# A change to a kernel

A Trainium2 kernel in raw Bass. Each change is traced through the code before it is run; then its result is given, and at the end why.

## The inputs

From the reference program:

~~~python
kernel_name = 'mk_prb_d1_jaxref_r8_79b53e'
~~~

The reference program's inputs, by name, type and shape:

~~~text
L0_attn_x: float32 [8, 256, 128]
L0_attn_norm_g: float32 [128]
L0_attn_norm_b: float32 [128]
L0_attn_Wq: float32 [128, 1024]
L0_attn_Wkv: float32 [128, 2048]
L0_attn_q_scale: float32 [64]
L0_attn_k_scale: float32 [64]
L0_attn_null_kv: float32 [16, 4, 64]
L0_attn_Wout: float32 [1024, 128]
L0_ffn_sg_w: float32 [256, 128]
L0_ffn_su_w: float32 [256, 128]
L0_ffn_sd_w: float32 [128, 256]
L0_ffn_router_w: float32 [8, 128]
L0_ffn_routing_bias: float32 [8]
L0_ffn_wg: float32 [8, 256, 128]
L0_ffn_wu: float32 [8, 256, 128]
L0_ffn_wd: float32 [8, 128, 256]
~~~

## The kernel

This version passes the check below. Parts that the changes do not touch are left out, as marked.

~~~python
from contextlib import ExitStack
import concourse.bass as bass
from concourse import mybir
F32 = mybir.dt.float32
F32R = mybir.dt.float32r
BF16 = mybir.dt.bfloat16
I32 = mybir.dt.int32
U32 = mybir.dt.uint32
ALU = mybir.AluOpType
ACT = mybir.ActivationFunctionType
AX = mybir.AxisListType
P = 128
BATCH, SEQ, DIM = 8, 256, 128
HEADS, DH, NNULL = 16, 64, 2
INNER = HEADS * DH
E, I, TOPK = 8, 256, 2
NT = BATCH * SEQ // P
TB = SEQ // P
PAIRS = HEADS // 2
K0 = NNULL + P
K1 = NNULL + SEQ
KS = K0 + K1
SIM_SCALE = 8.0
LN_EPS = 1e-5
L2_EPS2 = 1e-24
MASKED = -1e30
SLOPES = [2.0 ** (-0.5 * (h + 1)) for h in range(HEADS)]
SLOT_TILES = NT * TOPK + E - 1
SLOTS = SLOT_TILES * P
AHEAD = 5
DRAIN = 9
RX, RY, RH = 8, 4, 4
RP = 6
def build(nc, a, out):
    with ExitStack() as ctx:
        def sb(name, shape, dt=F32):
            return ctx.enter_context(nc.sbuf_tensor(name, shape, dt))
        def sem(name):
            return ctx.enter_context(nc.semaphore(name))
        bank = [ctx.enter_context(nc.psum_tensor(f"bank{i}", [P, 512], F32)) for i in range(8)]
        xg_dram = nc.dram_tensor("slot_x", [SLOTS, DIM], F32).ap()
        yg_dram = nc.dram_tensor("slot_y", [SLOTS, DIM], F32).ap()
# ... lines 43 to 56 left out
        unull = sb("unull", [96, DIM], F32R)
        wts = sb("wts", [P, NT, TOPK])
        slot = sb("slot", [P, NT, TOPK], I32)
        tile_expert = sb("tile_expert", [P, SLOT_TILES], I32)
        mhalf = sb("mhalf", [P, 64])
        rslope = sb("rslope", [P, HEADS])
        g_col, b_col = sb("g_col", [P, 1]), sb("b_col", [P, 1])
        arena_a = sb("arena_a", [P, HEADS * K1 + TB * INNER + PAIRS * SEQ])
        free_at = [0, NT * P, HEADS * K1, HEADS * K1 + NT * P]
        x_all, xc, sq0, xn1 = (arena_a[:, i:i + NT * P].rearrange("p (t d) -> p t d", d=DIM) for i in free_at)
        kT = arena_a[:, 0:PAIRS * K1].rearrange("p (c k) -> p c k", k=K1)
        qT = arena_a[:, HEADS * K1:HEADS * K1 + PAIRS * SEQ].rearrange("p (c q) -> p c q", q=SEQ)
        v = arena_a[:, HEADS * K1 + PAIRS * SEQ:HEADS * K1 + PAIRS * SEQ + TB * INNER].rearrange("p (t d) -> p t d", d=INNER)
        arena_b = sb("arena_b", [P, 11008])
        at = [0]
        def carve(n):
            at[0] += n
            return arena_b[:, at[0] - n:at[0]]
        raw_gu = carve(4 * E * P).rearrange("p (w g d) -> p w g d", w=2, d=DIM)
        raw_d = carve(E * I).rearrange("p (e i) -> p e i", i=I)
        raw_sgu = carve(4 * P).rearrange("p (w c d) -> p w c d", w=2, d=DIM)
        raw_sd = carve(I)
        raw_w = carve(3 * INNER)
        assert at[0] <= 11008
        at[0] = 0
        ktok = [carve(INNER) for _ in range(2)]
        qtok = [carve(INNER) for _ in range(2)]
        sqb = [carve(512) for _ in range(2)]
        loop_from = at[0]
        mth, mga = ([carve(I) for _ in range(2)] for _ in range(2))
        mh = [carve(I) for _ in range(RH)]
        mx_in = [carve(DIM) for _ in range(RX)]
        my = [carve(DIM) for _ in range(RY)]
        at[0] = loop_from
        sim = [carve(KS) for _ in range(2)]
        prob = carve(RP * KS).rearrange("p (h k) -> p h k", k=KS)
        th = carve(I)
        hs = carve(2 * I).rearrange("p (c q) -> p c q", q=SEQ)
        yT = carve(SEQ)
        xres = carve(TB * DIM).rearrange("p (t d) -> p t d", d=DIM)
        yg = carve(TB * TOPK * DIM).rearrange("p (t c d) -> p t c d", c=TOPK, d=DIM)
        z0, z1, z2 = (carve(TB * DIM).rearrange("p (t d) -> p t d", d=DIM) for _ in range(3))
        assert at[0] <= 11008
        probT = [sb(f"probT{i}", [P, 3 * P]) for i in range(2)]
        arena_r = sb("arena_r", [P, 2048], F32R)
        rt = [0]
        def carve_r(n):
            rt[0] += n
            return arena_r[:, rt[0] - n:rt[0]]
        xs1, xs2 = ([[carve_r(SEQ), carve_r(SEQ)]] for _ in range(2))
        mxT = [[carve_r(P), carve_r(P)] for _ in range(RH)]
        mhT = [sb(f"mhT{i}", [P, I]) for i in range(2)]
        rt[0] = 4 * SEQ
        for ring in (xs1, xs2):
            ring.append([carve_r(SEQ), carve_r(SEQ)])
        oT = [sb(f"oT{i}", [P, SEQ]) for i in range(2)]
        opair = bank[4][:, 0:SEQ]
        pnT = sb("pnT", [96, SEQ], F32R)
        pnull = sb("pnull", [P, TB, HEADS * NNULL])
        nmx = sb("nmx", [P, HEADS, TB])
        den = sb("den", [P, HEADS, TB])
        rden = sb("rden", [P, HEADS, TB])
        ssq = [sb(f"ssq{i}", [P, HEADS // 2]) for i in range(2)]
        ssm, rpow, rnorm = (sb(n, [P, 8, HEADS // 2]) for n in ("ssm", "rpow", "rnorm"))
        slot_now = sb("slot_now", [P, TB, TOPK], I32)
        w_now = sb("w_now", [P, TB, TOPK])
        rw_raw, rwT = sb("rw_raw", [E, DIM]), sb("rwT", [P, E + 1])
        rbias = sb("rbias", [P, E])
        scratch = sq0.rearrange("p t d -> p (t d)")
        at[0] = 0
        def three_d(n, m):
            at[0] += n * m
            return scratch[:, at[0] - n * m:at[0]].rearrange("p (n m) -> p n m", m=m)
        lg, lth, pr, top, place = (three_d(NT, E) for _ in range(5))
        oh, pick = ([three_d(NT, E) for _ in range(TOPK)] for _ in range(2))
        tot, incl, excl, off = (three_d(E, NT) for _ in range(4))
        cmp = three_d(SLOT_TILES, E)
        topi = sb("topi", [P, NT, 8], U32)
        topf = sb("topf", [P, NT, TOPK])
        lgs = sb("lgs", [P, NT, E])
        psum2, prec = sb("psum2", [P, NT]), sb("prec", [P, NT])
        iota_e, iota_s = sb("iota_e", [P, E]), sb("iota_s", [P, SLOT_TILES])
        ohs = sb("ohs", [P, NT, E], BF16)
        seg = sb("seg", [P, E, NT])
        ntile_i = sb("ntile_i", [P, E], I32)
        ntf, ntile, tend, tstart, base = (sb(n, [P, E]) for n in ("ntf", "ntile", "tend", "tstart", "base"))
        one8 = sb("one8", [P, E])
        slotf = sb("slotf", [P, NT, TOPK])
        tef, tef2 = sb("tef", [P, SLOT_TILES]), sb("tef2", [P, SLOT_TILES])
        xsum = [sb(f"xsum{i}", [P, NT]) for i in range(2)]
        nmean = [sb(f"nmean{i}", [P, NT]) for i in range(2)]
        vsum = [sb(f"vsum{i}", [P, NT]) for i in range(2)]
        var = [sb(f"var{i}", [P, NT]) for i in range(2)]
        rstd = [sb(f"rstd{i}", [P, NT]) for i in range(2)]
        qsc, ksc = sb("qsc", [P, 1]), sb("ksc", [P, 1])
        nraw = sb("nraw", [32, 2, DH])
        nsq, nss, nsm, nr = sb("nsq", [32, DH]), sb("nss", [32, 1]), sb("nsm", [32, 1]), sb("nr", [32, 1])
        nkT = sb("nkT", [P, HEADS * NNULL])
        nk2, nv2 = sb("nk2", [32, 2, DH]), sb("nv2", [32, 2, DH])
        nvT = probT[1][:, 0:PAIRS * 36]
        zeros = probT[0][:, 0:DIM]
        S = {n: sem(n) for n in [
            "x_in0", "x_in1", "rw_in", "small_in", "gu_in", "d_in", "w_in", "o_in", "zero_in",
            "consts", "poolc", "xc1_ready", "sq_ready", "var_ready", "rstd_ready", "xn1a_ready", "xn1b_ready", "xn2_ready",
            "nm2_ready", "pchain",
            "t_ps", "t_ev", "rw_ps", "rw_ev", "lg_ps", "lg_ready", "lth_ready", "ohs_ready", "rank_ps",
            "chain", "slots_ready", "scattered", "w_ps", "w_hi", "w_lo", "wraw_hi", "wraw_lo",
            "n_sm", "n_r", "n2_ready", "n_ps", "nvT_ready", "u_ps", "un_hi", "un_ready", "kdim_ready", "kt_null",
            "nvz",
            "m_xps", "m_xhi", "m_xlo", "m_gups", "m_th", "m_ga", "m_h", "m_hps", "m_hT", "m_yps", "m_yev",
            "xhi", "xlo", "ksq", "red", "ssm_ready", "pw", "r_ready", "kqn",
            "sh_th", "sh_a", "sh_h",
            "sps", "ttr", "exp", "rd", "pn", "ptps", "ptev_a", "ptev_d", "pvd", "oev", "oread",
            "pnc", "pn_hi", "pn_lo", "yev", "zc", "fin", "stored", "res_in", "gath", "passed", "now",
        ]}
        g = type("Sems", (), S)
        block = ctx.enter_context(nc.Block())
        m_in = [sem(f"m_in{r}") for r in range(RX)]
        filled = [sem(f"side{i}_filled") for i in range(2)]
        left = [sem(f"side{i}_left") for i in range(2)]
        m_out = [sem(f"m_out{r}") for r in range(RY)]
        def bc(ap, n):
            return ap.unsqueeze(2).to_broadcast([ap.shape[0], ap.shape[1], n])
        def front(ap, n):
            return ap.unsqueeze(1).to_broadcast([ap.shape[0], n, ap.shape[1]])
        def staged(st, lag):
            return st - lag if 0 <= st - lag < SLOT_TILES else None
        def uses(r, ring):
            return len(range(r, SLOT_TILES, ring))
        side = [bank[5], bank[7]]
        JOBS = [[(1, "next", "kq", 0, 1, 0), (2, "prev", "pn", 0, 0, 0), (4, "next", "kq", 0, 1, 1), (5, "next", "kq", 0, 0, 0),
                 (6, "next", "kq", 0, 0, 1), (7, "prev", "yt", 0, 0, 0), (8, "own", "v", 1, 0, 1), (11, "next", "kq", 1, 1, 1),
                 (12, "next", "kq", 1, 0, 0), (13, "next", "kq", 1, 0, 1), (14, "next", "v", 0, 0, 0), (15, "next", "v", 0, 0, 1)],
                [(0, "own", "tr", 1, 1, 0), (1, "own", "tr", 1, 1, 1), (2, "own", "tr", 1, 0, 0), (3, "own", "tr", 1, 0, 1),
                 (4, "own", "v", 1, 0, 0), (5, "own", "sh", 0, 0, 0), (7, "next", "kq", 1, 1, 0), (8, "own", "sh", 1, 0, 0),
                 (10, "next", "tr", 0, 1, 0), (11, "next", "tr", 0, 1, 1), (12, "next", "tr", 0, 0, 0), (13, "next", "tr", 0, 0, 1)]]
        FIRST_KQ = [[(0, "next", "kq", 0, 1, t), (1, "next", "kq", 0, 0, t), (2, "next", "kq", 1, 1, t), (3, "next", "kq", 1, 0, t)]
                    for t in range(TB)]
        READY = [[(0, "next", "tr", 0, 1, 0), (1, "next", "tr", 0, 0, 0), (2, "next", "v", 0, 0, 0)],
                 [(0, "next", "tr", 0, 1, 1), (1, "next", "tr", 0, 0, 1), (2, "next", "v", 0, 0, 1)]]
        PARTS = {"ahead": ("next",), "ready": ("next",), "first": ("next", "own"), "mid": ("next", "own", "prev"),
                 "last": ("own", "prev"), "drain": ("prev",)}
        def part_jobs(part, i):
            if part in ("ahead", "ready"):
                return (FIRST_KQ if part == "ahead" else READY)[i]
            return [job for job in JOBS[i] if job[1] in PARTS[part]]
        def count(part, i, until=HEADS):
            return sum(1 for job in part_jobs(part, i) if job[0] < until)
        def behind(part, b, s, lag):
            if s < lag:
                part, b, s = {"mid": "mid", "last": "mid", "drain": "last"}.get(part), b - 1, s + HEADS
            return [(part, b, job) for job in jobs(part, b, s - lag)] if part else []
# ... lines 209 to 226 left out
        def nth(c, w, t):
            return 4 * c + 2 * (1 - w) + t
        def head_at(part, s, lag):
            h = s - lag
            return h if (("own" if h >= 0 else "prev") in PARTS[part]) else None
        groups = [([raw_gu[:, w, 2 * e + c, :] for w in range(2) for c in range(2)],
                   [t[:, e, :] for t in egu], "gu") for e in range(E)]
# ... lines 234 to 238 left out
        EARLY = 4
        def splits(n):
            return sum(1 for _, dst, _ in groups[:n] if len(dst) == 2)
        def settled(eng):
            eng.sem_inc(g.passed, 1)
        @block.sync
        def _(sync):
# ... lines 246 to 260 left out
            sync.dma_start(wo[:], a["L0_attn_Wout"].rearrange("(c p) d -> p c d", p=P)).then_inc(g.o_in, 16)
            sync.wait_ge(g.scattered, 16 * NT * TOPK)
            sync.wait_ge(g.wraw_lo, 2)
            def experts():
                for st in range(SLOT_TILES + 7):
                    n = staged(st, 0)
                    if n is not None:
                        if n >= RX:
                            sync.wait_ge(g.m_xps, n - RX + 1)
                        sync.dma_start(mx_in[n % RX][:], xg_dram[n * P:(n + 1) * P, :]).then_inc(m_in[n % RX], 16)
                    n = staged(st, 7)
                    if n is not None:
                        sync.wait_ge(g.m_yev, n + 1)
                        sync.dma_start(yg_dram[n * P:(n + 1) * P, :], my[n % RY][:]).then_inc(m_out[n % RY], 16)
            experts()
            ov = out.rearrange("b (t p) d -> b p t d", p=P)
            xb = a["L0_attn_x"].rearrange("b (t p) d -> b p t d", p=P)
            for b in range(BATCH):
                sync.wait_ge(g.fin, b + 1)
                sync.dma_start(xres, xb[bass.ds(b, 1)].rearrange("a p t d -> p (a t) d")).then_inc(g.res_in, 16)
                sync.wait_ge(g.fin, b + 2)
                sync.dma_start(ov[bass.ds(b, 1)].rearrange("a p t d -> p (a t) d"), z2).then_inc(g.stored, 16)
            sync.wait_ge(g.stored, 16 * (BATCH + 1))
        @block.gpsimd
        def _(pool):
# ... lines 286 to 311 left out
            for half in range(2):
                tt = slice(half * NT // 2, (half + 1) * NT // 2)
                pool.wait_ge(g.var_ready, half + 1)
                gp.tensor_tensor(rstd[0][:, tt], var[0][:, tt], mhalf[:, tt], ALU.pow).then_inc(g.rstd_ready, 1)
            tt = slice(NT // 2, NT)
            pool.wait_ge(g.xc1_ready, 2)
            pool.wait_ge(g.rstd_ready, 2)
            gp.tensor_tensor(xn1[:, tt, :], xc[:, tt, :], bc(rstd[0][:, tt], DIM), ALU.mult).then_inc(g.xn1b_ready, 1)
            pool.wait_ge(g.nm2_ready, 1)
            gp.tensor_tensor(vsum[1][:], nmean[1][:], nmean[1][:], ALU.mult).then_inc(g.pchain, 1)
# ... lines 322 to 332 left out
            def scatter(n):
                pool.indirect_dma_start(xg_dram, bass.IndirectOffsetOnAxis(ap=slot[:, n // TOPK, n % TOPK:n % TOPK + 1], axis=0),
                                        xn1[:, n // TOPK, :], None).then_inc(g.scattered, 16)
            def norms(b, job):
                kind, c, w, t, i, n = job
# ... lines 338 to 350 left out
            def scale_by_norm(b, job):
                kind, c, w, t, i, n = job
                if kind == "kq":
                    j = nth(c, w, t)
                    pool.wait_ge(g.r_ready, 8 * (b + 1) + j + 1)
                    pool.wait_ge(left[i], n + 1)
                    rows = (qtok if w else ktok)[t][:, c * 512:(c + 1) * 512].rearrange("p (h d) -> p h d", d=DH)
                    gp.tensor_tensor(rows, rows, bc(rnorm[:, j, :], DH), ALU.mult).then_inc(g.kqn, 1)
            def split_for_queries(n):
                xs, cols = xs2[n % 2], bass.ds(n * SEQ, SEQ)
                gp.tensor_copy(xs[0], xn2T[:, cols]).then_inc(g.xhi, 1)
                pool.wait_ge(g.xhi, 2 * n + 1)
                gp.tensor_tensor(xs[1], xn2T[:, cols], xs[0].bitcast(F32), ALU.subtract).then_inc(g.xlo, 1)
            def entry(part, b, steps=range(HEADS)):
                whose = PARTS[part]
                nb = b + 1
                for s in steps:
                    if s == 0 and part == "first":
                        split_for_queries(1)
                    if s == 1 and "next" in whose and part != "ready":
                        for _, _, (kind, c, w, t, i, n) in (x for lag in range(1, HEADS) for x in behind(part, b, s, lag)):
                            if (kind, c) == ("sh", 1):
                                pool.wait_ge(filled[i], n + 1)
                        xs, cols = xs1[nb % 2], bass.ds(nb * SEQ, SEQ)
                        gp.tensor_copy(xs[0], xn1T[:, cols]).then_inc(g.xhi, 1)
                        pool.wait_ge(g.xhi, 2 * nb + 2)
                        gp.tensor_tensor(xs[1], xn1T[:, cols], xs[0].bitcast(F32), ALU.subtract).then_inc(g.xlo, 1)
                    h = head_at(part, s, 2)
                    for _, job_b, job in (behind(part, b, s, 1) if part != "ahead" else []):
                        norms(job_b, job)
                        scale_by_norm(job_b, job)
                    if h is not None and h % 2:
                        p = h // 2
                        pool.wait_ge(g.pn, TB * (HEADS * b + h + 1))
                        if p == 0 and part != "first":
                            pool.wait_ge(g.pn_hi, 2 * b)
                        settled(pool)
                        q = p % PAIRS
                        two = prob[:, (HEADS * b + h) % RP - 1:(HEADS * b + h) % RP + 1, :]
                        for t, c0 in ((0, 0), (1, K0)):
                            gp.tensor_copy(pnull[:, t, 4 * q:4 * q + 4].rearrange("p (h n) -> p h n", n=2),
                                           two[:, :, c0:c0 + NNULL]).then_inc(g.pnc, 1)
                    if s == 3 and "next" in whose and nb + 1 < BATCH:
                        for _, _, (kind, c, w, t, i, n) in (x for lag in range(1, HEADS) for x in behind(part, b, s, lag)):
                            if (kind, c, w, t) == ("kq", 1, 1, 1) and part != "first":
                                pool.wait_ge(filled[i], n + 1)
                        split_for_queries(nb + 1)
                    if s == 10 and "own" in whose:
                        pool.wait_ge(g.fin, b + 1)
                        settled(pool)
                        gp.tensor_copy(slot_now[:], slot[:, bass.ds(b * TB, TB), :]).then_inc(g.now, 1)
                        gp.tensor_copy(w_now[:], wts[:, bass.ds(b * TB, TB), :]).then_inc(g.now, 1)
                        pool.wait_ge(g.now, 2 * b + 2)
                        settled(pool)
                        for t in range(TB):
                            for c in range(TOPK):
                                pool.indirect_dma_start(yg[:, t, c, :], None, yg_dram,
                                                        bass.IndirectOffsetOnAxis(ap=slot_now[:, t, c:c + 1], axis=0)
                                                        ).then_inc(g.gath, 16)
            for n in range(NT * TOPK):
                if n == 8:
                    pool.wait_ge(g.n_sm, 1)
                    gp.tensor_tensor(nr[:], nsm[:], mhalf[0:32, 0:1], ALU.pow).then_inc(g.n_r, 1)
                scatter(n)
            for s in range(AHEAD):
                for _, job_b, job in behind("ahead", -1, s, 1):
                    norms(job_b, job)
                    scale_by_norm(job_b, job)
            for r in range(RY):
                pool.wait_ge(m_out[r], 16 * uses(r, RY))
            entry("first", 0)
            for b in range(1, BATCH - 1):
                entry("mid", b)
            entry("last", BATCH - 1)
            entry("drain", BATCH, range(DRAIN))
        @block.scalar
        def _(act):
            sc = nc.scalar
            act.dma_start(rw_raw[:], a["L0_ffn_router_w"]).then_inc(g.rw_in, 16)
            col = [("L0_attn_norm_g", g_col[:]), ("L0_attn_norm_b", b_col[:])]
            col += [(f"L0_attn_{w}_scale", t[r:r + DH, :]) for w, t in (("q", qsc), ("k", ksc)) for r in (0, DH)]
            act.dma_start(rbias[:], a["L0_ffn_routing_bias"].rearrange("(o e) -> o e", o=1).to_broadcast([P, E])).then_inc(g.small_in, 16)
            for n, t in col:
                act.dma_start(t, a[n].rearrange("(p o) -> p o", o=1)).then_inc(g.small_in, 16)
            act.dma_start(nraw[:], a["L0_attn_null_kv"].rearrange("h (n w) d -> (h n) w d", w=2)).then_inc(g.small_in, 16)
            def split_group(n):
                srcs, dst, _ = groups[n]
                if len(dst) == 1:
                    return
                w = len(srcs) * P
                act.wait_ge(g.w_ps, n + 1)
                sc.activation(dst[0], bank[n % EARLY][:, 0:w], ACT.Copy).then_inc(g.w_hi, 1)
            def squares(half):
                tt = slice(half * NT // 2, (half + 1) * NT // 2)
                act.wait_ge(g.xc1_ready, half + 1)
                sc.activation(sq0[:, tt, :], xc[:, tt, :], ACT.Square).then_inc(g.sq_ready, 1)
            def turned_out(i):
                act.wait_ge(g.t_ps, i + 1)
                cols = slice(i % 4 * 512, (i % 4 + 1) * 512)
                ps = bank[4 + i % 2][:]
                if i < 8:
                    sc.activation((xn2T if i < 4 else xn1T)[:, cols], ps, ACT.Copy).then_inc(g.t_ev, 1)
                else:
                    sc.activation(xn2T[:, cols], ps, ACT.Identity, scale=g_col[:, 0:1], bias=b_col[:, 0:1]).then_inc(g.t_ev, 1)
# ... lines 455 to 486 left out
            def nulls():
                act.wait_ge(g.u_ps, 1)
                for r in (0, 32):
                    sc.activation(unull[r:r + 32, :], bank[6][0:32, 320:320 + DIM], ACT.Copy).then_inc(g.un_hi, 1)
                for half in range(2):
                    r = slice(half * DH, half * DH + DH)
                    sc.activation(kT[r, :, 0:NNULL],
                                  nkT[r, :].rearrange("p (q c) -> p q c", c=4)[:, :, 2 * half:2 * half + 2],
                                  ACT.Copy).then_inc(g.kt_null, 1)
            def side_out(part, b, job):
# ... lines 497 to 506 left out
                if kind == "tr":
                    if c == 0 and part != "ready":
                        act.wait_ge(g.sps, HEADS * b + HEADS // 2)
                    if c == 1 and part != "first":
                        act.wait_ge(g.sps, HEADS * b)
                    tt = slice(t * P, (t + 1) * P)
                    if w == 0:
                        ins = sc.activation(kT[:, 4 * c:4 * c + 4, NNULL + t * P:NNULL + (t + 1) * P],
                                            side[i][:].rearrange("p (q k) -> p q k", k=P), ACT.Copy,
                                            scale=kdim[:, 0:1])
                    else:
                        ins = sc.activation(qT[:, 4 * c:4 * c + 4, tt],
                                            side[i][:].rearrange("p (q k) -> p q k", k=P), ACT.Copy)
                    ins.then_inc(left[i], 1)
                if kind == "v":
                    if part == "ready":
                        act.wait_ge(g.scattered, 16 * NT * TOPK)
                    if c == 0 and part != "ready":
                        act.wait_ge(g.pvd, PAIRS * b + PAIRS // 2)
                    if c == 1 and part != "first":
                        act.wait_ge(g.pvd, PAIRS * b)
                    sc.activation(v[:, t, c * 512:(c + 1) * 512], side[i][:], ACT.Copy).then_inc(left[i], 1)
# ... lines 529 to 532 left out
                if kind == "pn":
                    for r in (0, 64):
                        sc.activation(pnT[r:r + 32, :], side[i][0:32, 0:SEQ], ACT.Copy).then_inc(g.pn_hi, 1)
            def entry(part, b, steps=range(HEADS)):
                whose = PARTS[part]
                nb = b + 1
                for s in steps:
                    h = head_at(part, s, 5)
                    if h is not None and h % 2:
                        p = h // 2
                        act.wait_ge(g.pvd, PAIRS * b + p + 1)
# ... lines 544 to 548 left out
                    h = head_at(part, s, 3)
                    if h is not None and h % 2 == 1:
                        act.wait_ge(g.ptps, HEADS * b + h + 1)
                        if part != "first" or h >= 2:
                            act.wait_ge(g.pvd, PAIRS * b + h // 2)
                        sc.activation(probT[1][:], bank[3][:, 0:3 * P], ACT.Copy).then_inc(g.ptev_a, 1)
                    if s == 6 and "prev" in whose:
                        act.wait_ge(g.oread, PAIRS * b)
                        act.wait_ge(g.fin, b)
                        sc.activation(yT, bank[6][:, 0:SEQ], ACT.Copy).then_inc(g.yev, 1)
                    h = head_at(part, s, 1)
                    if h is not None:
                        if part != "first" or h >= RP:
                            act.wait_ge(g.ptps, HEADS * b + h - RP + 1)
                            act.wait_ge(g.pnc, 2 * (PAIRS * b + (h - RP) // 2 + 1))
                        act.wait_ge(g.ttr, TB * (HEADS * b + h + 1))
                        for t, c in ((0, slice(0, K0)), (1, slice(K0, KS))):
                            sc.activation(prob[:, (HEADS * b + h) % RP, c], sim[h % 2][:, c], ACT.Exp, scale=-1.0,
# ... lines 567 to 606 left out
        def _(dve):
            ve = nc.vector
            chain = [0]
            def link(ins):
                chain[0] += 1
                ins.then_inc(g.chain, 1)
                dve.wait_ge(g.chain, chain[0])
            def split_group(n):
                srcs, dst, _ = groups[n]
                w = len(srcs) * P
                if len(dst) == 1:
                    dve.wait_ge(g.w_ps, n + 1)
                    ve.tensor_copy(dst[0], bank[n % EARLY][:, 0:w]).then_inc(g.w_lo, 1)
                    return
                dve.wait_ge(g.w_hi, splits(n + 1))
                ve.tensor_tensor(dst[1], bank[n % EARLY][:, 0:w], dst[0].bitcast(F32), ALU.subtract).then_inc(g.w_lo, 1)
            for half, arrived in ((0, g.x_in0), (1, g.x_in1)):
                tt = slice(half * NT // 2, (half + 1) * NT // 2)
                dve.wait_ge(arrived, 16)
                link(ve.reduce_sum(xsum[0][:, tt], x_all[:, tt, :], AX.X))
                link(ve.tensor_scalar(nmean[0][:, tt], xsum[0][:, tt], -1.0 / DIM, None, ALU.mult))
                ve.tensor_tensor(xc[:, tt, :], x_all[:, tt, :], bc(nmean[0][:, tt], DIM), ALU.add).then_inc(g.xc1_ready, 1)
            for half in range(2):
                tt = slice(half * NT // 2, (half + 1) * NT // 2)
                dve.wait_ge(g.sq_ready, half + 1)
                link(ve.reduce_sum(vsum[0][:, tt], sq0[:, tt, :], AX.X))
                ve.tensor_scalar(var[0][:, tt], vsum[0][:, tt], 1.0 / DIM, LN_EPS, ALU.mult, ALU.add).then_inc(g.var_ready, 1)
            dve.wait_ge(g.rstd_ready, 1)
            dve.wait_ge(g.xc1_ready, 2)
            tt = slice(0, NT // 2)
            ve.tensor_tensor(xn1[:, tt, :], xc[:, tt, :], bc(rstd[0][:, tt], DIM), ALU.mult).then_inc(g.xn1a_ready, 1)
            dve.wait_ge(g.rstd_ready, 2)
            dve.wait_ge(g.lg_ps, 4)
# ... lines 640 to 652 left out
            link(last)
            link(ve.tensor_copy(topf[:], topi[:, :, 0:TOPK]))
            ve.tensor_tensor(psum2[:], top[:, :, 0], top[:, :, 1], ALU.add)
            dve.wait_ge(g.consts, 3)
            for c in range(TOPK):
                last = ve.tensor_tensor(oh[c], front(iota_e[:], NT), bc(topf[:, :, c], E), ALU.is_equal)
            link(last)
            ve.tensor_tensor(ohs[:], oh[0], oh[1], ALU.add).then_inc(g.ohs_ready, 1)
            link(ve.reciprocal(prec[:], psum2[:]))
            link(ve.tensor_tensor(wts[:], top[:, :, 0:TOPK], bc(prec[:], TOPK), ALU.mult))
            dve.wait_ge(g.rank_ps, 1)
            link(ve.tensor_copy(tot, bank[6][:, P:2 * P].rearrange("p (t e) -> p e t", e=E)))
# ... lines 665 to 674 left out
            link(ve.tensor_tensor(place, bank[6][:, 0:P].rearrange("p (t e) -> p t e", e=E),
                                  off.rearrange("p e t -> p t e"), ALU.add))
            for c in range(TOPK):
                link(ve.tensor_tensor(pick[c], oh[c], place, ALU.mult))
                link(ve.reduce_sum(slotf[:, :, c], pick[c], AX.X))
            ve.tensor_copy(slot[:], slotf[:]).then_inc(g.slots_ready, 1)
            link(ve.tensor_tensor(cmp, bc(iota_s[:], E), front(tstart[:], SLOT_TILES), ALU.is_ge))
            link(ve.reduce_sum(tef[:], cmp, AX.X))
# ... lines 683 to 708 left out
            dve.wait_ge(g.n_r, 1)
            for i in range(2):
                ve.tensor_scalar(nk2[:, i, :], nraw[:, 0, :], nr[:, 0:1], None, ALU.mult).then_inc(g.n2_ready, 1)
            def nulls():
                dve.wait_ge(g.un_hi, 2)
                ve.tensor_tensor(unull[64:96, :], bank[6][0:32, 320:320 + DIM], unull[0:32, :].bitcast(F32),
                                 ALU.subtract).then_inc(g.un_ready, 1)
            dve.sem_inc(g.fin, 1)
            dve.sem_inc(g.stored, 16)
            def side_out(part, b, job):
                kind, c, w, t, i, n = job
                nb = b + 1
                if kind == "sh":
                    dve.wait_ge(g.sh_th, 2 * b + c + 1)
                    ve.scalar_tensor_tensor(out=th, in0=th, scalar=1.0, in1=side[i][:, 0:SEQ],
                                            op0=ALU.add, op1=ALU.mult).then_inc(g.sh_a, 1)
                    dve.wait_ge(g.sh_a, 2 * b + c + 1)
                    ve.scalar_tensor_tensor(out=hs[:, c, :], in0=th, scalar=0.5, in1=side[i][:, SEQ:2 * SEQ],
                                            op0=ALU.mult, op1=ALU.mult).then_inc(g.sh_h, 1)
                    dve.wait_ge(g.sh_h, 2 * b + c + 1)
                    dve.sem_inc(left[i], 1)
                if kind == "pn":
                    dve.wait_ge(g.pn_hi, 2 * b)
                    ve.tensor_tensor(pnT[32:64, :], side[i][0:32, 0:SEQ], pnT[0:32, :].bitcast(F32),
                                     ALU.subtract).then_inc(g.pn_lo, 1)
                    dve.wait_ge(g.pn_lo, b)
                    dve.sem_inc(left[i], 1)
                if kind == "yt":
                    dve.wait_ge(filled[i], n + 1)
                    dve.wait_ge(g.res_in, 16 * b)
                    dve.wait_ge(g.gath, 16 * TB * TOPK * b)
                    dve.wait_ge(g.stored, 16 * b)
                    ve.tensor_tensor(z0, side[i][:, 0:SEQ].rearrange("p (t d) -> p t d", d=DIM), xres,
                                     ALU.add).then_inc(g.zc, 1)
                    for k, (src, dst) in enumerate(((z0, z1), (z1, z2))):
                        dve.wait_ge(g.zc, 2 * b - 1 + k)
                        if k == 0:
                            dve.sem_inc(left[i], 1)
                        for tt in range(TB):
                            ins = ve.scalar_tensor_tensor(out=dst[:, tt, :], in0=yg[:, tt, k, :],
                                                          scalar=w_now[:, tt, k:k + 1], in1=src[:, tt, :],
                                                          op0=ALU.mult, op1=ALU.add)
                        ins.then_inc(g.zc if k == 0 else g.fin, 1)
                if kind == "kq":
                    j = nth(c, w, t)
                    dve.wait_ge(g.ksq, 8 * nb + j + 1)
                    ve.reduce_sum(ssq[j % 2][:], sqb[j % 2].rearrange("p (h d) -> p h d", d=DH), AX.X).then_inc(g.red, 1)
                    dve.wait_ge(g.red, 8 * nb + j + 1)
                    if part != "ahead":
                        dve.wait_ge(g.r_ready, 8 * nb + j - 7)
                    ve.tensor_scalar(ssm[:, j, :], ssq[j % 2][:], L2_EPS2, None, ALU.max).then_inc(g.ssm_ready, 1)
            def row_maxima(part, b, s):
                h = head_at(part, s, 0)
                if h is not None:
                    dve.wait_ge(g.sps, HEADS * b + h + 1)
                    if part != "first" or h >= 2:
                        dve.wait_ge(g.exp, TB * (HEADS * b + h - 1))
                    settled(dve)
                    for t, c in ((0, slice(0, K0)), (1, slice(K0, KS))):
                        ve.tensor_tensor_reduce(out=sim[h % 2][:, c], in0=bank[h % 2][:, c], in1=bias[:, c],
                                                scale=-SLOPES[h], scalar=3e38, op0=ALU.add, op1=ALU.min,
                                                accum_out=nmx[:, h, t:t + 1]).then_inc(g.ttr, 1)
            def entry(part, b, steps=range(HEADS)):
                whose = PARTS[part]
                nb = b + 1
                for s in steps:
                    h = head_at(part, s, 2)
                    if h is not None:
                        dve.wait_ge(g.exp, TB * (HEADS * b + h + 1))
                        ve.reciprocal(rden[:, h % HEADS, :], den[:, h % HEADS, :]).then_inc(g.rd, 1)
                        dve.wait_ge(g.rd, HEADS * b + h + 1)
# ... lines 780 to 785 left out
                    for job in behind(part, b, s, 1):
                        side_out(*job)
                    if h is not None and h % 2 == 0:
                        dve.wait_ge(g.ptps, HEADS * b + h + 1)
                        if part != "first" or h >= 2:
# ... lines 791 to 825 left out
        def _(pe):
            te = nc.tensor
            def three(dst, lhs, rhs, first, last):
                te.matmul(dst, lhs[0], rhs[0], start=first, stop=False)
                te.matmul(dst, lhs[1], rhs[0], start=False, stop=False)
                return te.matmul(dst, lhs[0], rhs[1], start=False, stop=last)
            def transpose_group(n):
                srcs, _, _ = groups[n]
                if n == 0:
                    pe.wait_ge(g.gu_in, 32)
                if n == E:
                    pe.wait_ge(g.d_in, 64)
                if n >= EARLY:
                    pe.wait_ge(g.w_lo, n - EARLY + 1)
                for i, src in enumerate(srcs):
                    ins = te.transpose(bank[n % EARLY][:, i * P:(i + 1) * P], src, ident[:])
                ins.then_inc(g.w_ps, 1)
            pe.wait_ge(g.consts, 5)
            pe.wait_ge(g.rw_in, 16)
            te.transpose(bank[7][:, 0:E], rw_raw[:], ident[0:E, 0:E]).then_inc(g.rw_ps, 1)
            def tokens_turned(i):
                if i >= 2:
                    pe.wait_ge(g.t_ev, i - 1)
                src = (xc, xn1, x_all)[i // 4]
                for j in range(4):
                    ins = te.transpose(bank[4 + i % 2][:, j * P:(j + 1) * P], src[:, 4 * (i % 4) + j, :], ident[:])
                ins.then_inc(g.t_ps, 1)
            def logits(i):
                pe.wait_ge(g.t_ev, i + 1)
                for k in range(4 * i, 4 * i + 4):
                    ins = te.matmul(bank[6][:, k * (E + 1):(k + 1) * (E + 1)], xn2T[:, k * P:(k + 1) * P], rwT[:],
                                    start=True, stop=True)
                ins.then_inc(g.lg_ps, 1)
# ... lines 859 to 889 left out
            def nulls():
                pe.wait_ge(g.nvT_ready, 3)
                pe.wait_ge(g.o_in, 16)
                for p in range(PAIRS):
                    ins = te.matmul(bank[6][0:32, 320:320 + DIM], nvT[:, 32 * p:32 * p + 32], wo[:, p, :],
                                    start=p == 0, stop=p == PAIRS - 1)
                ins.then_inc(g.u_ps, 1)
            pe.wait_ge(g.w_lo, len(groups))
            pe.wait_ge(g.wraw_lo, 2)
            def side_job(job, b):
                kind, c, w, t, i, n = job
                nb = b + 1
                tt = slice(t * P, (t + 1) * P)
                if n > 0:
                    pe.wait_ge(left[i], n)
                if kind == "kq":
                    pe.wait_ge(g.xlo, 2 if isinstance(b, int) and b < 0 else 2 * nb + 2 - w)
                    ins = three(side[i][:], [x[:, tt] for x in (xs2 if w else xs1)[nb % 2]],
                                [x[:, c * 512:(c + 1) * 512] for x in (wq if w else wkv)], True, True)
                if kind == "tr":
                    src = (qtok if w else ktok)[t]
                    pe.wait_ge(g.kqn, 8 * (b if c else nb) + nth(c, w, t) + 1)
                    for q in range(4):
                        p = 4 * c + q
                        ins = te.transpose(side[i][:, q * P:(q + 1) * P], src[:, p * P:(p + 1) * P], ident[:])
                if kind == "v":
                    pe.wait_ge(g.xlo, 2 * (b if c else nb) + 2)
                    ins = three(side[i][:], [x[:, tt] for x in xs1[(b if c else nb) % 2]],
                                [x[:, INNER + c * 512:INNER + (c + 1) * 512] for x in wkv], True, True)
                if kind == "sh":
# ... lines 920 to 923 left out
                if kind == "pn":
                    pe.wait_ge(g.pnc, 2 * PAIRS * b)
                    for k in range(TB):
                        ins = te.transpose(side[i][0:32, k * P:(k + 1) * P], pnull[:, k, :], ident[:])
                if kind == "yt":
                    pe.wait_ge(g.yev, b)
                    for k in range(TB):
                        ins = te.transpose(side[i][:, k * P:(k + 1) * P], yT[:, k * P:(k + 1) * P], ident[:])
                ins.then_inc(filled[i], 1)
            def entry(part, b, steps=range(HEADS)):
                whose = PARTS[part]
                for s in steps:
                    todo = jobs(part, b, s)
                    h = head_at(part, s, 4)
                    if h is not None and h % 2:
                        p = h // 2
                        if part != "first" or p >= 1:
# ... lines 941 to 949 left out
                    if h is not None:
                        pe.wait_ge(g.pn, TB * (HEADS * b + h + 1))
                        if part != "first" or h >= 2:
                            pe.wait_ge(g.ptev_a if h % 2 else g.ptev_d, PAIRS * b + h // 2)
# ... lines 954 to 956 left out
                    h = head_at(part, s, 0)
                    if h is not None and h % 2 == 0:
                        if part != "first" or h >= 2:
                            pe.wait_ge(g.ttr, TB * (HEADS * b + h))
                        for q0, c0, c1 in ((0, 0, K0), (P, K0, KS)):
                            for half in range(2):
# ... lines 963 to 966 left out
                    for job in todo:
                        side_job(job, b)
                    if s == 5 and "prev" in whose:
                        pe.wait_ge(g.pn_lo, b)
                        te.matmul(bank[6][:, 0:SEQ], unull[:], pnT[:], start=False, stop=False)
                    h = head_at(part, s, 6)
                    if h is not None and h % 2:
                        p = h // 2
                        if p == 0 and part != "first":
                            pe.wait_ge(g.yev, b)
                        pe.wait_ge(g.oev, PAIRS * b + p + 1)
                        te.matmul(bank[6][:, 0:SEQ], wo[:, p % PAIRS, :], oT[p % 2][:], start=p == 0,
                                  stop=p == -1).then_inc(g.oread, 1)
                    if s == 13 and "own" in whose:
                        pe.wait_ge(g.sh_h, 2 * b + 2)
                        for c in range(2):
# ... lines 983 to 990 left out
            def expert_of(n):
                return pe.value_load(tile_expert[0:1, bass.ds(n, 1)], min_val=0, max_val=E - 1)
            def experts():
                e_of = {0: expert_of(0)}
                for st in range(SLOT_TILES + 5):
# ... lines 996 to 1010 left out
                    if n is not None:
                        pe.wait_ge(g.m_xlo, n + 1)
                        if n >= 2:
                            pe.wait_ge(g.m_h, n - 1)
                        w = [t[:, bass.ds(e_of[n], 1), :].rearrange("p o n -> p (o n)") for t in egu]
                        three(bank[2 + n % 2][:], mxT[n % RH], w, True, True).then_inc(g.m_gups, 1)
                        if n + 1 < SLOT_TILES:
# ... lines 1018 to 1039 left out
_INS = ['L0_attn_x', 'L0_attn_norm_g', 'L0_attn_norm_b', 'L0_attn_Wq', 'L0_attn_Wkv', 'L0_attn_q_scale',
        'L0_attn_k_scale', 'L0_attn_null_kv', 'L0_attn_Wout', 'L0_ffn_sg_w', 'L0_ffn_su_w', 'L0_ffn_sd_w',
        'L0_ffn_router_w', 'L0_ffn_routing_bias', 'L0_ffn_wg', 'L0_ffn_wu', 'L0_ffn_wd']
def kernel(**inputs):
# ... lines 1044 to 1049 left out
    for name in _INS:
        a = _np.ascontiguousarray(inputs[name])
        arrays[f"in_{name}_dram"] = a
        args[name] = nc.dram_tensor(f"in_{name}_dram", a.shape, _mybir.dt.from_np(a.dtype), kind="ExternalInput").ap()
    out = nc.dram_tensor("out_0_dram", inputs['L0_attn_x'].shape, _mybir.dt.float32, kind="ExternalOutput").ap()
# ... lines 1055 to 1058 left out
~~~

## The check

Each version is built for the chip and then run in the instruction-level simulator with its race detector on. The run must end, and the outputs must be finite and agree with the reference within bounds. A version can fail by a data race, a semaphore race, a deadlock, NaN or inf, wrong values, a read of memory that it has not written, or a refusal by the build. The simulator fills memory that was never written with NaN and refuses most reads of bytes that still belong to an earlier tile. The race detector takes semaphore waits and drains, with what follows from them, as order. Queue order serves between TensorE's matmuls and transposes, except in the row-tile case below; on another engine it does not order a compute instruction's write after an earlier compute instruction's read, whatever the distance. It also counts as data races, when nothing orders them, two engines on one PSUM bank and 32-partition quadrant, reads included; two matmuls from different row tiles of one tiling mode into one bank and quadrant; and two Pool instructions in which different Q7 cores both read or both write the same 16 partitions, the cores being counted from each operand's start partition. A wait on an engine's compute instruction covers its earlier compute instructions. Most reads of SBUF or PSUM bytes last written under another tensor's name are refused, padding included.

## Change 1, to the kernel above

~~~diff
--- before.py
+++ after.py
@@ -94,7 +94,8 @@
         hs = carve(2 * I).rearrange("p (c q) -> p c q", q=SEQ)
         yT = carve(SEQ)
         xres = carve(TB * DIM).rearrange("p (t d) -> p t d", d=DIM)
-        yg = carve(TB * TOPK * DIM).rearrange("p (t c d) -> p t c d", c=TOPK, d=DIM)
+        yg = [carve(TB * TOPK * DIM).rearrange("p (t c d) -> p t c d", c=TOPK, d=DIM),
+              sb("yg_odd", [P, TB, TOPK, DIM])]
         z0, z1, z2 = (carve(TB * DIM).rearrange("p (t d) -> p t d", d=DIM) for _ in range(3))
         assert at[0] <= 11008
         probT = [sb(f"probT{i}", [P, 3 * P]) for i in range(2)]
@@ -118,8 +119,8 @@
         rden = sb("rden", [P, HEADS, TB])
         ssq = [sb(f"ssq{i}", [P, HEADS // 2]) for i in range(2)]
         ssm, rpow, rnorm = (sb(n, [P, 8, HEADS // 2]) for n in ("ssm", "rpow", "rnorm"))
-        slot_now = sb("slot_now", [P, TB, TOPK], I32)
-        w_now = sb("w_now", [P, TB, TOPK])
+        slot_now = [sb(f"slot_now{i}", [P, TB, TOPK], I32) for i in range(2)]
+        w_now = [sb(f"w_now{i}", [P, TB, TOPK]) for i in range(2)]
         rw_raw, rwT = sb("rw_raw", [E, DIM]), sb("rwT", [P, E + 1])
         rbias = sb("rbias", [P, E])
         scratch = sq0.rearrange("p t d -> p (t d)")
@@ -395,17 +396,15 @@
                             if (kind, c, w, t) == ("kq", 1, 1, 1) and part != "first":
                                 pool.wait_ge(filled[i], n + 1)
                         split_for_queries(nb + 1)
-                    if s == 10 and "own" in whose:
-                        pool.wait_ge(g.fin, b + 1)
-                        settled(pool)
-                        gp.tensor_copy(slot_now[:], slot[:, bass.ds(b * TB, TB), :]).then_inc(g.now, 1)
-                        gp.tensor_copy(w_now[:], wts[:, bass.ds(b * TB, TB), :]).then_inc(g.now, 1)
+                    if s == 6 and "own" in whose:
+                        pool.wait_ge(g.fin, b)
+                        gp.tensor_copy(slot_now[b % 2][:], slot[:, bass.ds(b * TB, TB), :]).then_inc(g.now, 1)
+                        gp.tensor_copy(w_now[b % 2][:], wts[:, bass.ds(b * TB, TB), :]).then_inc(g.now, 1)
                         pool.wait_ge(g.now, 2 * b + 2)
-                        settled(pool)
                         for t in range(TB):
                             for c in range(TOPK):
-                                pool.indirect_dma_start(yg[:, t, c, :], None, yg_dram,
-                                                        bass.IndirectOffsetOnAxis(ap=slot_now[:, t, c:c + 1], axis=0)
+                                pool.indirect_dma_start(yg[b % 2][:, t, c, :], None, yg_dram,
+                                                        bass.IndirectOffsetOnAxis(ap=slot_now[b % 2][:, t, c:c + 1], axis=0)
                                                         ).then_inc(g.gath, 16)
             for n in range(NT * TOPK):
                 if n == 8:
@@ -745,8 +744,8 @@
                         if k == 0:
                             dve.sem_inc(left[i], 1)
                         for tt in range(TB):
-                            ins = ve.scalar_tensor_tensor(out=dst[:, tt, :], in0=yg[:, tt, k, :],
-                                                          scalar=w_now[:, tt, k:k + 1], in1=src[:, tt, :],
+                            ins = ve.scalar_tensor_tensor(out=dst[:, tt, :], in0=yg[(b - 1) % 2][:, tt, k, :],
+                                                          scalar=w_now[(b - 1) % 2][:, tt, k:k + 1], in1=src[:, tt, :],
                                                           op0=ALU.mult, op1=ALU.add)
                         ins.then_inc(g.zc if k == 0 else g.fin, 1)
                 if kind == "kq":
~~~

### Trace

1. Hunks, in order.
 - `yg` becomes a list: `yg[0]` is the old carve in `arena_b` (512 floats), and `yg[1]` is the new tensor `yg_odd`, [128, 2, 2, 128] F32, 2048 bytes per partition.
 - `slot_now` and `w_now` become pairs of small tensors.
 - Pool `entry`: the gather block moves from `s == 10` to `s == 6`. Its wait goes from `g.fin >= b + 1` to `g.fin >= b`, two `settled(pool)` go, and targets and indices use `b % 2`. Semaphores are `now`, `fin`, `gath`, `passed`.
 - VectorE `yt`: reads `yg[(b - 1) % 2]` and `w_now[(b - 1) % 2]`. Its waits are unchanged.

2. Space and placement. The carve total is unchanged, since one 512-float carve remains. Growth outside is 2048 + 16 + 16 bytes per partition. Some allocations are left out, so no total can be formed. Offsets in `arena_b`: `loop_from` is 4096 + 1024 = 5120; `sim` ends at 5896, `prob` at 8224, `th` at 8480, `hs` at 8992, `yT` at 9248, `xres` at 9504, so `yg[0]` covers 9504 to 10016. The expert rings end at 8704 and do not reach it. `raw_w` ends at 9984 and does overlap. Sync passes `sync.wait_ge(g.wraw_lo, 2)` before the expert stores, and Pool waits for all `m_out[r]` before `entry("first", 0)`, so the split of `raw_w` lies earlier. This closes.

3. Parity. Entry b gathers batch b into `[b % 2]`. The `yt` job in entry b finishes batch b - 1 and reads `[(b - 1) % 2]`. Entry 0 fills 0 and entry 1's `yt` reads 0; entry 7 fills 1 and the drain entry (b = 8) reads 7 % 2 = 1. `yg_odd`, `slot_now1` and `w_now1` are first written in entry 1, and first read by the gathers there (`slot_now1`) or by `yt` in entry 2. The indices agree.

4. Does `fin >= b` protect the buffer from overwriting? `dve.sem_inc(g.fin, 1)` gives 1, and each `yt` in entry b adds one at its last operation, giving b + 1. At entry 0 the wait is for 0 and passes at once, with no earlier user. At entry 2 it is for 2, reached by entry 1's `yt`, which read batch 0 from `yg[0]` and `w_now[0]`. At entry 7 it is for 7, reached by entry 6's `yt`, the reader of batch 5. The VectorE reads of the slot about to be refilled are therefore finished. Earlier gathers' reads of `slot_now` depend on what the `gath` wait proves, which step 7 takes up.

5. Removed lines. `settled(pool)` only increments `g.passed`; no printed line waits on it. `pool.wait_ge(g.now, 2 * b + 2)` remains, so the index tiles are written before the gathers. `slot` and `wts` come from VectorE setup. `wts` is written before `slot` on the same engine, and the expert pass that Pool waits on through `m_out` uses slots scattered by Pool itself. The lines waiting on `slots_ready` are left out. The new operands are SBUF copies and gathers on Pool, legal as before.

6. Can it deadlock? Pool at entry b, s = 6 needs `fin >= b`, which comes from `yt` at VectorE step 8 of entry b - 1 (job at step 7, lag 1). That `yt` needs gathers of batch b - 2, residuals and the previous store, none of which needs Pool beyond entry b - 1. Sync alternates `fin >= b + 1` and `fin >= b + 2`, untouched. No cycle appears.

7. What does `dve.wait_ge(g.gath, 16 * TB * TOPK * b)` now prove? Each batch adds 4 × 16 = 64 to `gath`. In entry 1 the wait is for 64, meant to be batch 0's four gathers.
 - Before the change, Pool waited at s = 10 for `fin >= 2`, given by entry 1's `yt`, which itself had passed `gath >= 64`. Batch 1's gathers therefore could not be issued until that wait was over.
 - After it, Pool at entry 1, s = 6 waits only for `fin >= 1`, which VectorE's setup increment already met. It then issues four gathers, each with `.then_inc(g.gath, 16)`, while VectorE has yet to reach `yt` at step 8.

8. Does another line order batch 0's completion ahead of batch 1's issue? Pool's printed `entry` has no wait on `gath`. `g.fin` at value 1 says nothing about batch 0's gathers. At s = 6 `head_at(part, s, 2)` gives 4, which is even, so the `pn` block is skipped. Nor would `pn` prove that a gather landed. Parts of `norms` are left out, but the printed chain for this transfer is `now`, `fin`, `gath`, and nothing else in it names a finished gather.

9. Does issue order on Pool's queue help? The Trainium skill's DMA page states that a transfer spreads over up to 16 engines finishing independently, that nothing orders DMAs across those engines, and that two DMAs in flight sharing one semaphore let a wait pass before the first has fully landed. Here 64 could be made of, say, 60 increments from batch 0 and 4 from batch 1. The wait at 64 can be met by different increments, and batch 1's increments are unordered with it. Separate `yg` buffers do not separate the count.

10. Middle trip, b = 4: the wait is for 256, and batch 4's gathers are issued after `fin >= 4`, which entry 3's `yt` gives on `gath >= 192`. Batch 3's 64 and batch 4's 64 can then be in flight together. The last trip, drain b = 8, waits for 512, the full total, and is clean. Entries 1 to 7 all show the fault.

11. Consequences: the `z1` and `z2` reads of `yg` could follow an incomplete gather, a data race that rests on the same ambiguous wait. In a usual timing batch 0 lands a whole entry earlier, so the values would likely be right and no deadlock arises.

12. Weighing: buffer reuse against VectorE's reads, parity, first writes and progress hold. The certain fault is the shared `gath` count, first met in entry 1, where increments for batch 1 are not ordered with VectorE's wait for batch 0. The data race is derived from it. The forecast is a semaphore race on `gath`.

Verdict before the run: it fails with a semaphore race (chance of passing: 5 in 100).

### Result

The version failed with a semaphore race.

~~~text
SemaphoreRace: DVE (I-4298) waits for semaphore $189 gath >= 64, which can be met by Pool (I-505) (incremented it to 16), Pool (I-508) (incremented it to 32), Pool (I-511) (incremented it to 48), Pool (I-514) (incremented it to 64) and also by Pool (I-508) (incremented it to 32), Pool (I-511) (incremented it to 48), Pool (I-514) (incremented it to 64), Pool (I-610) (incremented it to 80): on hardware the wait may pass after either.
~~~

## Trying a fix

Steps 7 and 9 found this. I-505 to I-514 are batch 0's gathers; I-610, which takes `gath` to 80, is batch 1's first, issued under `fin >= 1`. DVE's wait for 64 needs a count per parity, like the buffers, so that early issue survives.

~~~diff
--- before.py
+++ after.py
@@ -176,4 +176,5 @@
         filled = [sem(f"side{i}_filled") for i in range(2)]
         left = [sem(f"side{i}_left") for i in range(2)]
+        gath = [g.gath, sem("gath_odd")]
         m_out = [sem(f"m_out{r}") for r in range(RY)]
         def bc(ap, n):
@@ -406,5 +407,5 @@
                                 pool.indirect_dma_start(yg[b % 2][:, t, c, :], None, yg_dram,
                                                         bass.IndirectOffsetOnAxis(ap=slot_now[b % 2][:, t, c:c + 1], axis=0)
-                                                        ).then_inc(g.gath, 16)
+                                                        ).then_inc(gath[b % 2], 16)
             for n in range(NT * TOPK):
                 if n == 8:
@@ -736,5 +737,5 @@
                     dve.wait_ge(filled[i], n + 1)
                     dve.wait_ge(g.res_in, 16 * b)
-                    dve.wait_ge(g.gath, 16 * TB * TOPK * b)
+                    dve.wait_ge(gath[(b - 1) % 2], 16 * TB * TOPK * ((b + 1) // 2))
                     dve.wait_ge(g.stored, 16 * b)
                     ve.tensor_tensor(z0, side[i][:, 0:SEQ].rearrange("p (t d) -> p t d", d=DIM), xres,
~~~

The `yt` waits become 64, 64, 128, 128 up to 256, 256, each the whole count issued on its parity. The next gathers there follow `fin >= b`, which the `yt` that made that wait supplies, so they are ordered after it. One semaphore is added. The remaining risk is a left-out use of `gath`, or later Pool work that leaned on the removed `fin >= b + 1`; a pass is likely. Chance of passing: 86 in 100.

The patched version passed the check.

The run confirms that one count per parity removes the `gath` race and that the moved gathers bring no second fault the check finds; the patched version was not run on a chip. The patch cures the fault: Pool waits no longer than the change allowed, so the early issue at `s == 6` stays. It gives up only one more semaphore, `gath_odd`. No other printed line needs mending.

## Why change 1 failed

The rule that decides: an increment that a wait does not count is safe when it is ordered after the wait, or after the increments that the wait counted. Batch 1's gathers were ordered after neither. In the passing kernel, `pool.wait_ge(g.fin, b + 1)` held them until entry 1's `yt` had ended, after its own `gath` wait.

The Trainium skill's DMA page gives the ground on the hardware: DMAs in flight that share a semaphore can satisfy a wait before the earlier one has landed, seen on trn2 as stale data. A chip is therefore exposed; how often here is not known.

The trace in hindsight. Steps 7 and 8 decided it: the `fin >= 1` wait is already met, and no printed Pool line in `entry` waits on `gath`. The message counts whole gathers of 16; step 9's split of 60 and 4 is the chip's finer version under the skill page.

Recounted, these hold: `yg[0]` at 9504 to 10016, 64 per batch, 192 and 256 in the middle trip, 512 at the drain.

Step 4 left the reuse of `slot_now` open; it hangs on the same ambiguous wait. In the patched version `fin >= b` follows the wait for batch b - 2's gathers on that parity, which closes it, and the data race of step 11 goes with it. Step 2's reading of `raw_w` and step 5's of `slots_ready` rest partly on left-out lines.

To carry over. When a DMA destination is double-buffered and its issue moves ahead of the consumer's wait, check whether the next batch's DMAs, where they increment the same semaphore, are ordered after that wait or after the increments that it counts. If they are ordered after neither, either give each buffer in flight its own count, with the wait's target recomputed per buffer, or make the issuing engine wait for the earlier batch's full count before it issues the next.
